# A change to a kernel

A Trainium2 kernel in Tile. Each change is traced through the code before it is run; then its result is given, and at the end why.

## The inputs

From the reference program:

~~~python
kernel_name = 'mk_conv_seq_d4_conv_nchw128_f8d26d'
~~~

The reference program's inputs, by name, type and shape:

~~~text
x: float32 [2, 128, 64, 64]
L0_conv_gn_w: float32 [128]
L0_conv_gn_b: float32 [128]
L0_conv_w_qkv: float32 [384, 128]
L0_conv_b_qkv: float32 [384]
L0_conv_w_proj: float32 [128, 128]
L0_conv_b_proj: float32 [128]
L1_conv_cv1_w: float32 [64, 128, 3, 3]
L1_conv_cv1_g: float32 [64]
L1_conv_cv1_b: float32 [64]
L1_conv_conv0_w: float32 [128, 64, 9, 9]
L1_conv_conv0_g: float32 [128]
L1_conv_conv0_b: float32 [128]
L1_conv_offx_w: float32 [18, 64, 3, 3]
L1_conv_offx_b: float32 [18]
L1_conv_offx_g: float32 [18]
L1_conv_offx_beta: float32 [18]
L1_conv_dscx_w: float32 [128, 64, 9]
L1_conv_dscx_b: float32 [128]
L1_conv_gnx_g: float32 [128]
L1_conv_gnx_b: float32 [128]
L1_conv_offy_w: float32 [18, 64, 3, 3]
L1_conv_offy_b: float32 [18]
L1_conv_offy_g: float32 [18]
L1_conv_offy_beta: float32 [18]
L1_conv_dscy_w: float32 [128, 64, 9]
L1_conv_dscy_b: float32 [128]
L1_conv_gny_g: float32 [128]
L1_conv_gny_b: float32 [128]
L1_conv_fuse_w: float32 [128, 384, 1, 1]
L1_conv_fuse_g: float32 [128]
L1_conv_fuse_b: float32 [128]
L2_conv_w1: float32 [128, 128, 3, 3]
L2_conv_b1: float32 [128]
L2_conv_w2: float32 [128, 128, 3, 3]
L2_conv_b2: float32 [128]
L3_conv_ln_w: float32 [128]
L3_conv_ln_b: float32 [128]
L3_conv_W_in: float32 [512, 128]
L3_conv_conv_w: float32 [256, 1, 4]
L3_conv_conv_b: float32 [256]
L3_conv_W_xp: float32 [40, 256]
L3_conv_W_dt: float32 [256, 8]
L3_conv_b_dt: float32 [256]
L3_conv_A_log: float32 [256, 16]
L3_conv_Dp: float32 [256]
L3_conv_W_out: float32 [128, 256]
L3_conv_W_fuse: float32 [128, 512]
L3_conv_b_fuse: float32 [128]
~~~

## The kernel

This version passes the check below. Parts that the changes do not touch are left out, as marked.

~~~python
from contextlib import ExitStack
import numpy as np
import concourse.bass as bass
import concourse.tile as tile
from concourse import mybir
from concourse.masks import make_identity
from concourse._compat import with_exitstack
F32 = mybir.dt.float32
F16 = mybir.dt.float16
BF16 = mybir.dt.bfloat16
F32R = mybir.dt.float32r
I32 = mybir.dt.int32
AF = mybir.ActivationFunctionType
ALU = mybir.AluOpType
AX = mybir.AxisListType
PSUM = bass.MemoryType.PSUM
P = 128
NB = 2
HW = 64
L = HW * HW
BLK = 512
NBLK = L // BLK
RB = BLK // HW
NH = 4
CH = P // NH
K9 = 9
KC = K9 // 2
HP = HW + 2
H8 = HW + 2 * KC
N_STATE = 16
DTR = 8
VEC = [
# ... lines 33 to 39 left out
VI = {n: i for i, n in enumerate(VEC)}
class Ctx:
    pass
def interior(g, b, r0=0, rows=HW):
    return g.xa[:, b, 1 + r0 : 1 + r0 + rows, 1 : 1 + HW]
def columns(g, b, w0, n):
    return g.xa[:, b, 1 : 1 + HW, 1 + w0 : 1 + w0 + n].rearrange("p h w -> p w h")
def img(t):
    return t.rearrange("p (r w) -> p r w", w=HW)
def vec(g, name):
    i = VI[name]
    return g.vecs[:, i : i + 1]
def group_affine(g, sm, ps_tile, mv, grp, gamma, beta, eps, unbias):
    nc = g.nc
    nc.tensor.matmul(ps_tile[:, 0:1], grp, mv[:, 0:1], start=True, stop=True)
    mg = sm.tile([P, 1], F32, name="ga_mg")
    nc.vector.tensor_copy(mg, ps_tile[:, 0:1])
    dm = sm.tile([P, 1], F32, name="ga_dm")
    nc.vector.tensor_sub(dm, mv[:, 0:1], mg)
    vt = sm.tile([P, 1], F32, name="ga_vt")
    nc.vector.scalar_tensor_tensor(vt, dm, dm, mv[:, 1:2], ALU.mult, ALU.add)
    nc.tensor.matmul(ps_tile[:, 1:2], grp, vt, start=True, stop=True)
    sd = sm.tile([P, 1], F32, name="ga_sd")
    nc.scalar.activation(sd, ps_tile[:, 1:2], AF.Sqrt, bias=eps, scale=unbias)
    rs = sm.tile([P, 1], F32, name="ga_rs")
    nc.vector.reciprocal(rs, sd)
    sc = sm.tile([P, 1], F32, name="ga_sc")
    nc.vector.tensor_mul(sc, rs, gamma)
    tm = sm.tile([P, 1], F32, name="ga_tm")
    nc.vector.tensor_mul(tm, mg, sc)
    sh = sm.tile([P, 1], F32, name="ga_sh")
    nc.vector.tensor_sub(sh, beta, tm)
    return sc, sh
def flat(ap):
    return ap.rearrange("p r w -> p (r w)")
def layer0(g, I):
    nc, tc = g.nc, g.tc
    with ExitStack() as ctx:
        w = ctx.enter_context(tc.tile_pool(name="l0w", bufs=1))
        dr = ctx.enter_context(tc.tile_pool(name="l0dr", bufs=1, space=bass.MemoryType.DRAM))
        wv = w.tile([P, P], F32, name="wv")
        nc.scalar.dma_start(wv, I["wvT"])
        wpt = w.tile([P, P], F32, name="wpt")
        nc.scalar.dma_start(wpt, I["wprojT"])
        wp3 = w.tile([96, NH, P], F32, name="wp3")
        nc.scalar.dma_start(wp3, I["wproj3"])
        flag = w.tile([1, 1], I32, name="flag")
        bo = w.tile([P, 1], F32, name="bo")
        q4 = [w.tile([P, L], F32, name=f"q4{i}") for i in range(2)]
        k4 = [w.tile([P, L // BLK, P], F32, name=f"k4{i}") for i in range(2)]
        qd = [dr.tile([P, L], F32, name=f"qd{b}") for b in range(NB)]
        kd = [dr.tile([P, L], F32, name=f"kd{b}") for b in range(NB)]
        v3 = [w.tile([P, L // P, NH, P], BF16, name=f"v3{b}") for b in range(NB)]
        with ExitStack() as pctx:
            pw = pctx.enter_context(tc.tile_pool(name="l0pw", bufs=1))
            sm = pctx.enter_context(tc.tile_pool(name="l0psm", bufs=2))
            cp = pctx.enter_context(tc.tile_pool(name="l0cp", bufs=3))
            psq = pctx.enter_context(tc.tile_pool(name="l0psq", bufs=3, space=PSUM))
            psg = pctx.enter_context(tc.tile_pool(name="l0psg", bufs=2, space=PSUM))
            wqk = pw.tile([P, 4, P], F32, name="wqk")
            nc.scalar.dma_start(wqk, I["wqkT"])
            grp = pw.tile([P, P], F32, name="grp")
            nc.scalar.dma_start(grp, I["grp_mod"])
            hsel = pw.tile([P, NH], F32, name="hsel")
            nc.scalar.dma_start(hsel, I["hsel"])
            top = pw.tile([P, NB, 2, NBLK], F32, name="top")
            cs = pw.tile([P, NBLK, 2, BLK], F32, name="cs")
            for k in range(NBLK):
                nc.scalar.dma_start(cs[:, k], I["cossin"][:, :, k * BLK : (k + 1) * BLK])
            bv = pw.tile([P, 1], F32, name="bv")
            nc.scalar.dma_start(bv, I["bv"].unsqueeze(1))
            pb = psg.tile([P, BLK], F32, name="pm")
# ... lines 112 to 115 left out
            def group_norm(b):
                st = sm.tile([P, NBLK, 6], F32, name="st")
                for k in range(NBLK):
                    nc.vector.bn_stats(st[:, k, :], interior(g, b, k * RB, RB).rearrange("p r w -> p r w"))
                mv = sm.tile([P, 2], F32, name="mv")
                nc.vector.bn_aggr(mv, st.rearrange("p k s -> p (k s)"))
                pg = psg.tile([P, BLK], F32, name="pm")
                n = float(P // 4 * L)
                sc, sh = group_affine(g, sm, pg, mv, grp, vec(g, "gn_w"), vec(g, "gn_b"), g.eps6, n / (n - 1.0))
                for k in range(NBLK):
                    xv = interior(g, b, k * RB, RB)
                    nc.scalar.activation(xv, xv, AF.Identity, bias=sh, scale=sc)
            def rotated(b, k, j):
                n1 = ("bq", "bk")[j]
                pq = psq.tile([P, 2, BLK], F32, name="pq")
                for i in range(2):
                    nc.tensor.matmul(pq[:, i, :], wqk[:, 2 * j + i, :], interior(g, b, k * RB, RB), start=True, stop=True)
                t1 = sm.tile([P, BLK], F32, name="rt1")
                nc.vector.scalar_tensor_tensor(t1, pq[:, 0, :], vec(g, n1), cs[:, k, 0, :], ALU.add, ALU.mult)
                t2 = sm.tile([P, BLK], F32, name="rt2")
                nc.vector.scalar_tensor_tensor(t2, pq[:, 1, :], vec(g, n1 + "s"), cs[:, k, 1, :], ALU.add, ALU.mult)
                t3 = cp.tile([P, BLK], F32, name="rt3")
# ... lines 138 to 142 left out
            def values(b, k):
                pv = psg.tile([P, BLK], F32, name="pm")
# ... lines 145 to 150 left out
                v32 = sm.tile([P, 4, NH, CH], F32, name="v32")
# ... lines 152 to 173 left out
            t4 = pw.tile([P, NB, 2], F32, name="t4")
            nc.vector.tensor_reduce(t4, top, AX.X, ALU.max)
            nc.vector.tensor_mul(t4, t4, t4)
            pn = psg.tile([P, BLK], F32, name="pm")
# ... lines 178 to 181 left out
            hn = pw.tile([1, NB, 2, NH], F32, name="hn")
            nc.vector.tensor_copy(hn.rearrange("p b j h -> p (b j h)"), pn[0:1, : NB * 2 * NH])
            pr = pw.tile([1, NB, NH], F32, name="pr")
            nc.vector.tensor_mul(pr, hn[:, :, 0, :], hn[:, :, 1, :])
            ok = pw.tile([1, NB, NH], F32, name="ok")
            nc.vector.tensor_scalar(ok, pr, 81.0, None, ALU.is_lt)
            okm = pw.tile([1, 1], F32, name="okm")
# ... lines 189 to 195 left out
def load_head(g, qd, kd, q4, k4, n):
    b, h = divmod(n, NH)
    rows = slice(h * CH, (h + 1) * CH)
    src = kd[b][rows, :].rearrange("p (j r m) -> p j r m", r=4, m=P)
    for r in range(4):
        g.nc.sync.dma_start(k4[n % 2][r * CH : (r + 1) * CH], src[:, :, r, :])
        g.nc.sync.dma_start(q4[n % 2][r * CH : (r + 1) * CH, :], qd[b][rows, :])
def attend(g, v3, wpt, bo, qd, kd, q4, k4):
    nc, tc = g.nc, g.tc
    NS = L // P
    GR = 2
    with ExitStack() as ctx:
        ap = ctx.enter_context(tc.tile_pool(name="l0ap", bufs=1))
        sm = ctx.enter_context(tc.tile_pool(name="l0asm", bufs=2))
        ep = ctx.enter_context(tc.tile_pool(name="l0ep", bufs=8))
        pss = ctx.enter_context(tc.tile_pool(name="l0pss", bufs=3, space=PSUM))
        psa = ctx.enter_context(tc.tile_pool(name="l0psa", bufs=2, space=PSUM))
        att = {}
        def scores(group):
            ps = pss.tile([P, GR, BLK], F32, name="ps")
            for i, (b, h, qb, kb) in enumerate(group):
                rows = slice((kb % 4) * CH, (kb % 4 + 1) * CH)
                nc.tensor.matmul(
                    ps[:, i, :], k4[h % 2][rows, kb // 4, :], q4[h % 2][rows, qb * BLK : (qb + 1) * BLK],
                    start=True, stop=True,
                )
            e = ep.tile([P, GR, BLK], F16, name="e16")
            n = len(group)
            nc.scalar.activation(e[:, :n, :], ps[:, :n, :], AF.Exp)
            return e
        acc = None
        def weigh(group, e):
            nonlocal acc
            for i, (b, h, qb, kb) in enumerate(group):
                if kb == 0:
                    acc = psa.tile([P, BLK], F32, name="acc")
                nc.tensor.matmul(acc, v3[b][:, kb, h, :], e[:, i, :], start=(kb == 0), stop=(kb == NS - 1))
                if kb == NS - 1:
                    normalise(b, h, qb, acc)
                    if h == NH - 1:
                        done.append((b, qb))
        def normalise(b, h, qb, acc):
            if qb == h == 0:
                att[b] = ap.tile([P, L], F32, name="att")
            rec = sm.tile([96, BLK], F32, name="rec")
# ... lines 241 to 243 left out
            parts = sm.tile([CH, 3, BLK], F32, name="parts")
# ... lines 245 to 251 left out
        def project(b, qb):
            pp = pss.tile([P, GR, BLK], F32, name="ps")
            nc.tensor.matmul(pp[:, 0, :], wpt, att[b][:, qb * BLK : (qb + 1) * BLK], start=True, stop=True)
            xv = interior(g, b, qb * RB, RB)
            nc.vector.scalar_tensor_tensor(xv, img(pp[:, 0, :]), bo, xv, ALU.add, ALU.add)
# ... lines 257 to 259 left out
        held, done = [], []
# ... lines 261 to 275 left out
def attend_any(g, v3, wp3, bo, qd, kd, q4):
    nc, tc = g.nc, g.tc
    NS = L // P
    with ExitStack() as ctx:
        big = ctx.enter_context(tc.tile_pool(name="l0big", bufs=1))
        sm = ctx.enter_context(tc.tile_pool(name="l0sm", bufs=2))
        at = ctx.enter_context(tc.tile_pool(name="l0at", bufs=2))
        pss = ctx.enter_context(tc.tile_pool(name="l0ps2", bufs=2, space=PSUM))
        pst = ctx.enter_context(tc.tile_pool(name="l0pst", bufs=2, space=PSUM))
        pso = ctx.enter_context(tc.tile_pool(name="l0pso", bufs=1, space=PSUM))
        id16 = big.tile([P, P], F16, name="id16")
        nc.vector.tensor_copy(id16, g.ident)
        for b in range(NB):
# ... lines 289 to 291 left out
            def scores(qt, h):
                rows = slice(h * CH, (h + 1) * CH)
                s16 = at.tile([P, L], F16, name="s16")
                mx = sm.tile([P, 4], F32, name="mx")
                for j in range(4):
                    ps = pss.tile([P, 2, BLK], F32, name="ps")
# ... lines 298 to 311 left out
                nm16 = sm.tile([P, 1], F16, name="nm16")
                with nc.allow_low_precision("the reference's softmax is in float16"):
                    nc.vector.tensor_reduce(nm16, mx, AX.X, ALU.max, negate=True)
                nm = sm.tile([P, 1], F32, name="nm")
                nc.vector.tensor_scalar(nm, nm16, 8.0, None, ALU.add)
                e16 = at.tile([P, L], F16, name="e16s")
                return s16, nm, e16
            for qt in range(NS):
                aT = sm.tile([96, NH, P], F32, name="aT")
                for h in range(NH):
                    s16, nm, e16 = scores(qt, h)
                    nc.scalar.activation(e16, s16, AF.Exp, bias=nm)
                    pt = at.tile([P, NS, P], F16, name="pt")
                    for j in range(4):
                        pp = pst.tile([P, 8, P], F16, name="pp")
# ... lines 327 to 330 left out
                    po = pso.tile([P, P], F32, name="po")
                    for s in range(NS):
                        nc.tensor.matmul(po, v3[b][:, s, h, :], pt[:, s, :], start=(s == 0), stop=(s == NS - 1))
                    rec = sm.tile([96, P], F32, name="recs")
# ... lines 335 to 337 left out
                pp = pso.tile([P, P], F32, name="pm")
# ... lines 339 to 342 left out
def layer1(g, I):
    nc, tc = g.nc, g.tc
    with ExitStack() as ctx:
        big = ctx.enter_context(tc.tile_pool(name="l1big", bufs=1))
        hz = big.tile([P, H8, H8], F32, name="hz")
        fw = big.tile([P, 3, P], F32, name="fw")
        nc.scalar.dma_start(fw, I["fuseT"])
        stem_and_wide(g, I, hz, fw)
        pp = ctx.enter_context(tc.tile_pool(name="l1p", bufs=1))
        grp = pp.tile([P, P], F32, name="grp1")
        nc.scalar.dma_start(grp, I["grp_div"])
        dsc = pp.tile([P, 2, P], F32, name="dsc")
        dsw = pp.tile([P, 2, KC, P], F32, name="dsw")
# ... lines 356 to 359 left out
        dr = ctx.enter_context(tc.tile_pool(name="l1dr", bufs=1, space=bass.MemoryType.DRAM))
        pos = dr.tile([64, L], F32, name="pos")
# ... lines 362 to 364 left out
def stem_and_wide(g, I, hz, fw):
    nc, tc = g.nc, g.tc
    RP = 16
    NP = HW // 2
    NQ = K9 // 3
    CW = (H8 - 2) // 2
    with ExitStack() as ctx:
        a = ctx.enter_context(tc.tile_pool(name="l1a", bufs=1))
        wk = ctx.enter_context(tc.tile_pool(name="l1awk", bufs=2))
        ps = ctx.enter_context(tc.tile_pool(name="l1ps", bufs=8, space=PSUM))
        cw = a.tile([P, 9, 64], F32, name="cw")
        nc.sync.dma_start(cw, I["cv1T"])
        w0 = a.tile([P, K9, NQ, 3, P], F32, name="w0")
# ... lines 378 to 385 left out
        w1 = a.tile([P, K9, NQ, P], F32, name="w1")
        comb = [a.tile([P, 2, HW, CW], F32, name=f"comb{i}") for i in range(3)]
# ... lines 388 to 390 left out
        def wide_weights(t0):
            g0, g1, g2 = (w0[:, t0 : t0 + 3, :, x, :] for x in range(3))
            u = w1[:, t0 : t0 + 3]
            nc.vector.tensor_add(u, g0, g2)
            nc.vector.tensor_add(u, u, g1)
            nc.vector.tensor_scalar(u, u, 0.5, None, ALU.mult)
            nc.vector.tensor_sub(g1, u, g1)
        def stem(k):
            r0 = k * RB
            pc = ps.tile([P, BLK], F32, name="m")
# ... lines 401 to 419 left out
        def product(m, x, b, k):
            half = slice(64 * b, 64 * b + 64)
            for dy in sorted(range(K9), key=lambda d: abs(d - KC)):
                i0, i1 = max(0, KC - dy - k * RP), min(RP, HW + KC - dy - k * RP)
                for q in range(NQ):
                    x0 = 3 * q + (x > 0)
                    r0 = k * RP + i0 + dy - KC
                    src = comb[(0, 1, 2, 0)[x]][half, x0 % 2, r0 : r0 + i1 - i0, x0 // 2 : x0 // 2 + NP]
                    w = w1[half, dy, q, :] if x == 1 else w0[half, dy, q, (0, 0, 1, 2)[x], :]
                    yield lambda m=m, w=w, src=src, i0=i0, i1=i1, f=(dy == KC and q == 0), l=(dy == 2 * KC and q == NQ - 1): (
                        nc.tensor.matmul(m[:, i0 * NP : i1 * NP], w, src, start=f, stop=l)
                    )
        def fuse(k, o):
            for b in range(NB):
                for h in range(2):
                    pf = ps.tile([P, BLK], F32, name="m")
                    nc.tensor.matmul(pf, fw[:, 0, :], flat(o[b][:, h * RB : (h + 1) * RB, :]), start=True, stop=True)
                    xv = interior(g, b, k * RP + h * RB, RB)
                    if h:
                        nc.scalar.copy(xv, img(pf))
                    else:
                        nc.vector.tensor_copy(xv, img(pf))
        with tc.manual_schedule():
# ... lines 443 to 447 left out
            for k in range(HW // RP):
                m, y, o = {}, {}, {}
                for n, x in enumerate((1, 2, 0, 3)):
                    for b in range(NB):
                        m[x, b] = ps.tile([P, BLK], F32, name="m")
# ... lines 453 to 455 left out
                    for b in range(NB):
                        if x == 1:
                            m1 = wk.tile([P, BLK], F32, name=f"m1{b}", bufs=1)
                            nc.scalar.copy(m1, m[1, b])
                            y[b] = [wk.tile([P, BLK], F32, name=f"y{i}{b}") for i in range(2)]
# ... lines 461 to 464 left out
                        else:
# ... lines 466 to 468 left out
                            if x == 0:
                                o[b] = wk.tile([P, RP, HW], F32, name=f"o{b}", bufs=1)
# ... lines 471 to 478 left out
def offsets(g, I, hz, pos):
    nc, tc = g.nc, g.tc
    with ExitStack() as ctx:
        a = ctx.enter_context(tc.tile_pool(name="l1o", bufs=1))
        sm = ctx.enter_context(tc.tile_pool(name="l1osm", bufs=2))
        ps = ctx.enter_context(tc.tile_pool(name="l1ops", bufs=2, space=PSUM))
        ow = a.tile([P, 9, 64], F32, name="ow")
        nc.scalar.dma_start(ow, I["offT"])
        ov = a.tile([P, 3], F32, name="ov")
        cmat = a.tile([P, 64], F32, name="cmat")
        grid = a.tile([P, NBLK // 2, BLK], F32, name="grid")
# ... lines 490 to 494 left out
        ob = a.tile([P, 1], F32, name="ob")
        nc.vector.scalar_tensor_tensor(ob, ov[:, 0:1], ov[:, 1:2], ov[:, 2:3], ALU.mult, ALU.add)
        yt = a.tile([64, L], F32, name="yt")
        def conv(k):
            pc = ps.tile([P, BLK], F32, name="pc")
            for t in range(9):
                dy, dx = divmod(t, 3)
                x0 = KC - 1 + dx
                for e in range(2):
                    y0 = (k + e) * RB + KC - 1 + dy
                    nc.tensor.matmul(
                        pc[64 * e : 64 * e + 64, :], ow[:, t, :], hz[:, y0 : y0 + RB, x0 : x0 + HW],
                        start=(t == 0), stop=(t == 8),
                    )
            return pc
        def place(k, pc):
            th = sm.tile([P, BLK], F32, name="th")
            nc.scalar.activation(th, pc, AF.Tanh, bias=ob, scale=ov[:, 0:1])
            pu = ps.tile([P, BLK], F32, name="pu")
# ... lines 514 to 516 left out
            y0 = sm.tile([P, BLK], F32, name="y0")
# ... lines 518 to 537 left out
def snakes(g, ctx, hz, pos, dsc, dsw, grp, fw):
    nc, tc = g.nc, g.tc
    CN = 4
    NT = KC
    FAR = KC + 1
    NCH = (HW + NT - 1 + CN - 1) // CN
    RING = 16
    sm = ctx.enter_context(tc.tile_pool(name="l1sm", bufs=2))
    om = ctx.enter_context(tc.tile_pool(name="l1om", bufs=3))
    bp = ctx.enter_context(tc.tile_pool(name="l1b", bufs=1))
    wk = ctx.enter_context(tc.tile_pool(name="l1wk", bufs=4))
    psb = ctx.enter_context(tc.tile_pool(name="l1psb", bufs=2, space=PSUM))
    psf = ctx.enter_context(tc.tile_pool(name="l1psf", bufs=4, space=PSUM))
    psa = ctx.enter_context(tc.tile_pool(name="l1psa", bufs=1, space=PSUM))
    lines = bp.tile([P, RING // CN, CN, 64], F32, name="lines")
    feat = bp.tile([P, NB, RING, NT, HW], F32, name="feat")
    oraw = bp.tile([P, NB, L], F32, name="oraw")
    hats = {}
    later = []
    sf = sm.tile([P, NB, NBLK, 6], F32, name="st2", bufs=1)
    def transposed(di, n):
        if di > 1 or n >= HW // CN:
            return
        pt = psb.tile([P, BLK], F32, name="pb")
        v = pt[:, : CN * 64].rearrange("p (i c) -> p i c", c=64)
        for i in range(CN):
            u = n * CN + i + KC
            for b in range(NB):
                half = slice(64 * b, 64 * b + 64)
                line = hz[half, KC : KC + HW, u] if di == 0 else hz[half, u, KC : KC + HW]
                nc.tensor.matmul(v[half, i, :], line, g.ident[half, half], start=True, stop=True)
        nc.scalar.mul(lines[:, n % (RING // CN)], v, -1.0)
    def positions(di, m):
        if di > 1:
            return
        hats[di, m] = wk.tile([P, 2, NT, CN, HW], F32, name="hats")
        for b in range(NB):
            for x in range(2):
                o = (32 * di + 9 * b + FAR * x) * L + m * CN * HW
                src = pos.rearrange("r x -> (r x)")[o : o + NT * (L - HW)].rearrange("(t x) -> t x", x=L - HW)
                nc.sync.dma_start(
                    hats[di, m][64 * b : 64 * b + 64, x].rearrange("p t i h -> p t (i h)"),
                    src[:, : CN * HW].partition_broadcast(64),
                )
    def hat(di, m):
        if di < 2:
            v = hats[di, m].rearrange("p x t i h -> p (x t i h)")
            nc.scalar.activation(v, v, AF.Abs, bias=vec(g, "npixel"))
            nc.vector.tensor_scalar(v, v, 1.0, 0.0, ALU.subtract, ALU.min)
    def sample(di, m, i):
        pf = [psf.tile([P, 2, NT, HW], F32, name="pf") for b in range(NB)]
# ... lines 589 to 615 left out
    def convolve(di, j, st):
        acc = [psa.tile([P, RB, HW], F32, name=f"acd{b}") for b in range(NB)]
# ... lines 618 to 642 left out
    def affine(di, st):
        mv = sm.tile([P, NB, 2], F32, name="mv1")
# ... lines 645 to 647 left out
        pg = psb.tile([P, BLK], F32, name="pb")
        nc.tensor.matmul(pg[:, 0:NB], grp, mv[:, :, 0], start=True, stop=True)
        t = [sm.tile([P, NB], F32, name=f"af{i}") for i in range(5)]
# ... lines 651 to 662 left out
    def share(di, b, j, c):
        v = {}
        def silu():
            v["o"] = om.tile([P, BLK], F32, name="osil2")
            src = oraw[:, b, j * BLK : (j + 1) * BLK]
            nc.scalar.activation(v["o"], src, AF.Silu, bias=c[1][:, b : b + 1], scale=c[0][:, b : b + 1])
            v["p"] = psb.tile([P, BLK], F32, name="pb")
            nc.tensor.matmul(v["p"], fw[:, 1 + di, :], v["o"], start=True, stop=True)
        def add():
            v["f"] = columns(g, b, j * RB, RB) if di == 0 else interior(g, b, j * RB, RB)
            nc.vector.tensor_add(v["f"], v["f"], img(v["p"]))
            if di == 1:
                nc.scalar.activation(v["f"], v["f"], AF.Silu, bias=vec(g, "fuse_b"), scale=vec(g, "fuse_g"))
        def stats():
            if di == 1:
                nc.vector.bn_stats(sf[:, b, j, :], v["f"].rearrange("p r w -> p r w"))
                if j == NBLK - 1:
                    gate_stats(g, sm, b, sf[:, b])
        return silu, add, stats
    def in_turn(blocks):
        turns = []
        for n in range(len(blocks) + 2):
            turns.append([blocks[n - k][k] for k in range(3) if 0 <= n - k < len(blocks)])
        return turns
    with tc.manual_schedule():
# ... lines 688 to 692 left out
        for n in range(2 * NCH):
            di, m = divmod(n, NCH)
            if m == 0:
                st = sm.tile([P, NB, NBLK, 6], F32, name="st1")
# ... lines 697 to 705 left out
            if n == NCH:
                c = affine(0, st0)
                later = in_turn([share(0, b, j, c) for j in range(NBLK) for b in range(NB)])
            for _ in range(3):
                if later:
                    for f in later.pop(0):
                        f()
        c = affine(1, st)
        later = in_turn([share(1, b, j, c) for b in range(NB) for j in range(NBLK)])
        for fs in later:
            for f in fs:
                f()
def gate_stats(g, sm, b, st):
    nc = g.nc
    mv = sm.tile([P, 2], F32, name="mv2")
    nc.vector.bn_aggr(mv, st.rearrange("p k s -> p (k s)"))
    nc.vector.tensor_scalar(g.stat[:, b, 0:1], mv[:, 0:1], -1.0, None, ALU.mult)
    den = sm.tile([P, 1], F32, name="den")
    nc.vector.tensor_scalar(den, mv[:, 1:2], 4.0 * L / (L - 1.0), 4.0e-4, ALU.mult, ALU.add)
    nc.vector.reciprocal(g.stat[:, b, 1:2], den)
def gate(g, b, r0, rows, e, xr, eng):
    nc = g.nc
    nc.sync.dma_start(xr, g.xs[b][:, r0 * HW : (r0 + rows) * HW])
    fu = interior(g, b, r0, rows)
    nc.scalar.activation(img(e), fu, AF.Square, bias=g.stat[:, b, 0:1])
    nc.scalar.activation(e, e, AF.Sigmoid, bias=g.half, scale=g.stat[:, b, 1:2])
    nc.vector.tensor_mul(img(e), img(e), fu)
    eng.tensor_add(fu, img(xr), img(e))
def pair_weights(g, I, pool, stage):
    nc = g.nc
    g.pw = []
    for n, scale in ((1, 1.0), (2, 1.0 / 3.0)):
        raw = stage.tile([P, 3, 3, P], F32, name=f"raw{n}")
        nc.scalar.dma_start(raw.rearrange("p y x o -> p (y x) o"), I[f"w{n}T"])
        u = pool.tile([P, 3, 4, P], F32, name=f"u{n}")
# ... lines 741 to 747 left out
def layer2(g, I):
    nc, tc = g.nc, g.tc
    RP = 16
    NP = HW // 2
    with ExitStack() as ctx:
        a = ctx.enter_context(tc.tile_pool(name="l2a", bufs=1))
        wk = ctx.enter_context(tc.tile_pool(name="l2wk", bufs=2))
        ps = ctx.enter_context(tc.tile_pool(name="l2ps", bufs=8, space=PSUM))
        b23 = a.tile([P, 1], F32, name="b23")
        nc.vector.tensor_scalar(b23, vec(g, "b2"), 1.0 / 3.0, None, ALU.mult)
        v = [[a.tile([P, 4, HP, NP], F32, name=f"v{j}{b}") for b in range(NB)] for j in range(2)]
# ... lines 759 to 762 left out
        mid = [a.tile([P, RP, HP], F32, name=f"mid{i}") for i in range(2)]
# ... lines 764 to 766 left out
        def combine(dst, k, src):
            o = dst[:, :, 1 + k * RP : 1 + (k + 1) * RP, :]
            d = [src[:, :, i : i + 2 * NP - 1 : 2] for i in range(4)]
            nc.vector.tensor_add(o[:, 1], d[1], d[2])
            nc.vector.tensor_sub(o[:, 2], d[2], d[1])
            nc.gpsimd.tensor_sub(o[:, 0], d[0], d[2])
            nc.gpsimd.tensor_sub(o[:, 3], d[1], d[3])
        def gated(b, k):
            if g.gates:
                t = v[1][1][:, k, 1:65, :].rearrange("p r i -> p (r i)")
                gate(g, b, k * RP, RP, t[:, :1024], t[:, 1024:], nc.gpsimd if b else nc.vector)
        def image_rows(b, k):
            return g.xa[:, b, 1 + k * RP : 1 + (k + 1) * RP, :]
        def block(step, j, b, k):
            m = {}
            for x in (1, 2, 0, 3):
                m[x] = ps.tile([P, BLK], F32, name="m")
# ... lines 784 to 789 left out
            m1 = wk.tile([P, BLK], F32, name="m1")
            nc.scalar.activation(m1, m[1], AF.Identity, bias=vec(g, "b1") if j == 0 else b23)
            y = [wk.tile([P, BLK], F32, name=f"y{i}") for i in range(2)]
# ... lines 793 to 812 left out
        NK = HW // RP
# ... lines 814 to 825 left out
def layer3(g, I, out):
    nc, tc = g.nc, g.tc
    NJ = 4
    ND = 3
    NNG = N_STATE // NJ
    HB = 3
    with ExitStack() as ctx:
        a = ctx.enter_context(tc.tile_pool(name="l3a", bufs=1))
        dr = ctx.enter_context(tc.tile_pool(name="l3dr", bufs=2, space=bass.MemoryType.DRAM))
        psd = ctx.enter_context(tc.tile_pool(name="l3psd", bufs=3, space=PSUM))
        psb = ctx.enter_context(tc.tile_pool(name="l3psb", bufs=2, space=PSUM))
        psy = ctx.enter_context(tc.tile_pool(name="l3psy", bufs=1, space=PSUM))
        psm = ctx.enter_context(tc.tile_pool(name="l3psm", bufs=2, space=PSUM))
        winz = a.tile([P, 2, P], F32, name="winz")
        nc.sync.dma_start(winz, I["winzT"])
        wxp = a.tile([P, 2, 40], F32, name="wxp")
        nc.sync.dma_start(wxp, I["wxpT"])
        wdt = a.tile([40, 2, P], F32, name="wdt")
        nc.sync.dma_start(wdt[32:40], I["wdtT"])
        am = a.tile([P, 2, 4, NNG], F32, name="am")
        nc.sync.dma_start(am, I["alog4"])
        onesm = a.tile([P, P], F32, name="onesm")
        nc.vector.memset(onesm, 1.0 / P)
        mt = a.tile([P, 2, 4, P], F32, name="mt")
        wcs = a.tile([P, 2, 4, P], F32, name="wcs")
        with ExitStack() as sctx:
            st = sctx.enter_context(tc.tile_pool(name="l3st", bufs=1))
            wout = st.tile([P, 2, P], F32, name="wout")
            nc.sync.dma_start(wout, I["wout"])
            wfu = st.tile([P, 4, P], F32, name="wfu")
            nc.sync.dma_start(wfu, I["wfuseT"])
            for hf in range(2):
                pw = psb.tile([P, BLK], F32, name="pbc")
                nc.tensor.matmul(pw, wout[:, hf, :], wfu.rearrange("p d o -> p (d o)"), start=True, stop=True)
                nc.vector.tensor_copy(mt[:, hf].rearrange("p d o -> p (d o)"), pw)
            winx = st.tile([P, 2, P], F32, name="winx")
            nc.sync.dma_start(winx, I["winX"])
            for hf in range(2):
                pw = psb.tile([P, BLK], F32, name="pbc")
                for s in range(4):
                    ws = st.tile([P, P], F32, name="ws", bufs=2)
# ... lines 867 to 869 left out
        d4 = ctx.enter_context(tc.tile_pool(name="l3d4", bufs=2))
        wk = ctx.enter_context(tc.tile_pool(name="l3wk", bufs=4))
        up = ctx.enter_context(tc.tile_pool(name="l3u", bufs=2))
        ck = ctx.enter_context(tc.tile_pool(name="l3ck", bufs=2))
        sel = a.tile([4 * N_STATE, 2 * NNG, NJ, 32], F32R, name="sel")
# ... lines 875 to 879 left out
        less = a.tile([2 * N_STATE, 32], F32R, name="less")
        nc.vector.tensor_scalar(less, g.ident[0:32, 0:32], -1.0, None, ALU.mult)
        fold = a.tile([P, 32], F32, name="fold")
        for j in range(NJ):
            nc.vector.tensor_copy(fold[32 * j : 32 * j + 32], g.ident[32 * j : 32 * j + 32, 32 * j : 32 * j + 32])
        ddp = a.tile([P, 2, P], F32, name="ddp")
        for hf in range(2):
            nc.vector.tensor_scalar(ddp[:, hf, :], g.ident, vec(g, f"dp_{hf}"), None, ALU.mult)
        hl = a.tile([P, 2, NNG, 4, 1], F32, name="hl")
        xns = [a.tile([P, HW + 2 * HB, HW], F32, name=f"xn{b}") for b in range(NB)]
        N = {}
        def ln_mean(b, k):
            N[k, "mean"] = psm.tile([P, BLK], F32, name="pm3")
            nc.tensor.matmul(N[k, "mean"], onesm, interior(g, b, k * RB, RB), start=True, stop=True)
        def ln_square(b, k):
            if b == 0:
                t = wk.tile([P, 4, BLK], F32, name="db")
                N[k, "xc"], N[k, "sq"] = t[:, 0, :], t[:, 1, :]
            else:
                N[k, "xc"] = ck.tile([P, BLK], F32, name="xc", bufs=1)
                N[k, "sq"] = ck.tile([P, BLK], F32, name="sq", bufs=1)
            xc = N[k, "xc"]
            nc.vector.tensor_sub(img(xc), interior(g, b, k * RB, RB), img(N[k, "mean"]))
            nc.scalar.activation(N[k, "sq"], xc, AF.Square)
        def ln_var(b, k):
            N[k, "var"] = psm.tile([P, BLK], F32, name="pm3")
            nc.tensor.matmul(N[k, "var"], onesm, N[k, "sq"], start=True, stop=True)
        def ln_scale(b, k):
            nc.scalar.activation(N[k, "sq"], N[k, "var"], AF.Ln, bias=g.eps5)
            nc.scalar.activation(N[k, "sq"], N[k, "sq"], AF.Exp, scale=-0.5)
            nc.gpsimd.tensor_mul(N[k, "xc"], N[k, "xc"], N[k, "sq"])
        def ln_store(b, k):
            xn = xns[b]
            nc.scalar.activation(
                flat(xn[:, HB + k * RB : HB + (k + 1) * RB, :]), N[k, "xc"], AF.Identity, bias=vec(g, "ln_b"), scale=vec(g, "ln_w")
            )
        def columns_halo(b):
            xn = xns[b]
            top, bot = xn[:, 0:HB, :], xn[:, HB + HW :, :]
            nc.gpsimd.tensor_copy(top[:, :, 1:], xn[:, HW : HW + HB, : HW - 1])
            nc.gpsimd.memset(top[:, :, 0:1], 0.0)
            nc.gpsimd.tensor_copy(bot[:, :, : HW - 1], xn[:, HB : 2 * HB, 1:])
            nc.gpsimd.memset(bot[:, :, HW - 1 :], 0.0)
        def rows_halo(b):
            nc.gpsimd.memset(xns[b][:, HB - 1, HW - HB :], 0.0)
            nc.gpsimd.memset(xns[b][:, HB + HW, :HB], 0.0)
        dirs = ((2, True, False), (3, True, True), (0, False, False), (1, False, True))
        blocks = [
            (b, nd, c)
            for b in range(NB)
            for nd in range(4)
            for c in (range(NBLK - 1, -1, -1) if dirs[nd][2] else range(NBLK))
        ]
        NBK = len(blocks)
        S = {}
        def window(blk, shift):
            b, nd, c = blk
            xn = xns[b]
            if dirs[nd][1]:
                r0 = HB - shift
                return xn[:, r0 : r0 + HW, c * RB : (c + 1) * RB].rearrange("p h w -> p w h")
            f0 = HB * HW + c * BLK - shift
            return flat(xn)[:, f0 : f0 + BLK]
        def shaped(blk, t):
            return img(t) if dirs[blk[1]][1] else t
        def conv(i, hf):
            blk = blocks[i]
            sgn = -1 if dirs[blk[1]][2] else 1
            pu = S[i]["pu", hf] = psm.tile([P, BLK], F32, name="pm3")
            for s in range(4):
                nc.tensor.matmul(shaped(blk, pu), wcs[:, hf, s, :], window(blk, sgn * s), start=(s == 0), stop=(s == 3))
        def conv_silu(i):
            u = S[i]["u"] = up.tile([P, 2, BLK], F32, name="u")
            for hf in range(2):
                nc.scalar.activation(u[:, hf, :], S[i].pop(("pu", hf)), AF.Silu, bias=vec(g, f"cb_{hf}"))
            nc.scalar.preload_act_table_set("natural_log_exp_and_others")
        def zproj(i):
            S[i]["pz"] = []
            for hf in range(2):
                pz = psm.tile([P, BLK], F32, name="pm3")
                nc.tensor.matmul(shaped(blocks[i], pz), winz[:, hf, :], window(blocks[i], 0), start=True, stop=True)
                S[i]["pz"].append(pz)
        def zproj_silu(i):
            z = S[i]["z"] = up.tile([P, 2, BLK], F32, name="z")
            for hf, pz in enumerate(S[i].pop("pz")):
                nc.scalar.activation(z[:, hf, :], pz, AF.Silu)
            nc.scalar.preload_act_table_set("natural_log_exp_and_others")
        def xproj(i):
            S[i]["px"] = px = psm.tile([P, BLK], F32, name="pm3")
            for hf in range(2):
                nc.tensor.matmul(px[:40, :], wxp[:, hf, :], S[i]["u"][:, hf, :], start=(hf == 0), stop=(hf == 1))
        def xproj_copy(i):
            px = S[i].pop("px")
            S[i]["xd"] = ck.tile([40, BLK], F32, name="xd", bufs=1)
            nc.scalar.copy(S[i]["xd"], px[:40, :])
            bc = S[i]["bc"] = ck.tile([4 * N_STATE, BLK], F32R, name="bc")
            nc.scalar.copy(bc[0:32], px[0:32, :])
        def bc_store(i):
            S[i]["bx"] = dr.tile([2 * N_STATE, BLK], F32, name="bx")
            nc.sync.dma_start(S[i]["bx"], S[i]["xd"][: 2 * N_STATE])
        def xproj_rest(i):
            pl = S[i]["pl"] = psm.tile([P, BLK], F32, name="pm3")
            for hf in range(2):
                nc.tensor.matmul(pl[:32, :], wxp[:, hf, 0:32], S[i]["u"][:, hf, :], start=(hf == 0), stop=False)
            nc.tensor.matmul(pl[:32, :], less, S[i]["bc"][0:32], start=False, stop=True)
        def rest_copy(i):
            nc.scalar.copy(S[i]["bc"][32:64], S[i].pop("pl")[0:32, :])
        def delta(i, hf):
            pdt = S[i]["pdt", hf] = psm.tile([P, BLK], F32, name="pm3")
            nc.tensor.matmul(pdt, wdt[32:40, hf, :], S[i]["xd"][32:40], start=True, stop=True)
        def softplus(i, hf):
            pdt = S[i].pop(("pdt", hf))
            dd = S[i]["dd", hf] = ck.tile([P, 2, BLK], F32, name="dd")
            nc.scalar.activation(dd[:, 1, :], pdt, AF.Abs, bias=vec(g, f"bdt_{hf}"))
            nc.scalar.activation(dd[:, 0, :], pdt, AF.Relu, bias=vec(g, f"bdt_{hf}"))
            nc.scalar.activation(dd[:, 1, :], dd[:, 1, :], AF.Exp, scale=-1.0)
            nc.scalar.activation(dd[:, 1, :], dd[:, 1, :], AF.Ln, bias=g.one)
        def spread(i, hf):
            s_ = S[i]
            dd = s_["dd", hf]
            nc.gpsimd.tensor_add(dd[:, 0, :], dd[:, 0, :], dd[:, 1, :])
            nc.gpsimd.tensor_mul(dd[:, 1, :], dd[:, 0, :], s_["u"][:, hf, :])
        def spread_store(i, hf):
            S[i]["dx", hf] = dr.tile([P, 2, BLK], F32, name="dx")
            nc.sync.dma_start(S[i]["dx", hf], S[i].pop(("dd", hf)))
        def spread_load(i, hf):
            s_ = S[i]
            dx = s_.pop(("dx", hf))
            dd4 = d4.tile([P, 2, 4, BLK], F32, name="dd4")
            for x in range(2):
                src = dx[:, x, :].rearrange("(q c) t -> c q t", c=32)
                for j in range(NJ):
                    nc.sync.dma_start(dd4[32 * j : 32 * j + 32, x], src)
            s_["d4", hf] = dd4
        def weights(k):
            i, hf, ng = groups[k]
            pb = psb.tile([P, BLK], F32, name="pbc")
            nc.tensor.matmul(pb, sel[:, ng].rearrange("p j c -> p (j c)"), S[i]["bc"], start=True, stop=True)
            G[k] = {"pb": pb}
        def copies(i, x, ng):
            t = S[i][x, ng] = ck.tile([P, BLK], F32, name=f"{x}4_{ng}", bufs=1)
            r0 = NJ * ng + (N_STATE if x == "c" else 0)
            for j in range(NJ):
                nc.sync.dma_start(t[32 * j : 32 * j + 32], S[i]["bx"][r0 + j].partition_broadcast(32))
        def db_dve(k):
            i, hf, ng = groups[k]
            x, n = G[k], ND
            x["db"] = wk.tile([P, 4, BLK], F32, name="db")
            nc.vector.tensor_tensor(
                x["db"][:, :n, :], x.pop("pb").unsqueeze(1).to_broadcast([P, n, BLK]), S[i]["d4", hf][:, 1, :n, :], ALU.mult
            )
        def db_pool(k):
            i, hf, ng = groups[k]
            x, n = G[k], ND
            nc.gpsimd.tensor_tensor(
                x["db"][:, n:, :], S[i]["b", ng].unsqueeze(1).to_broadcast([P, 4 - n, BLK]), S[i]["d4", hf][:, 1, n:, :], ALU.mult
            )
        def expo(k, q):
            i, hf, ng = groups[k]
            da = psd.tile([P, BLK], F32, name="da")
            nc.scalar.activation(da, S[i]["d4", hf][:, 0, q, :], AF.Exp, scale=am[:, hf, q, ng : ng + 1])
            G[k]["da", q] = da
        def scan(k, q):
            i, hf, ng = groups[k]
            d0, d1 = G[k].pop(("da", q)), G[k]["db"][:, q, :]
            if dirs[blocks[i][1]][2]:
                d0, d1 = d0[:, ::-1], d1[:, ::-1]
            first = i % NBLK == 0
            nc.vector.tensor_tensor_scan(d1, d0, d1, 0.0 if first else hl[:, hf, ng, q, :], ALU.mult, ALU.add)
        def keep(k, h):
            i, hf, ng = groups[k]
            last = 0 if dirs[blocks[i][1]][2] else BLK - 1
            qs = slice(2 * h, 2 * h + 2)
            nc.scalar.copy(hl[:, hf, ng, qs], G[k]["db"][:, qs, last : last + 1])
        def cmul(k, h):
            i, hf, ng = groups[k]
            v = G[k]["db"][:, 2 * h : 2 * h + 2, :]
            nc.gpsimd.tensor_mul(v, v, S[i]["c", ng].unsqueeze(1).to_broadcast([P, 2, BLK]))
        def sums(k):
            i, hf, ng = groups[k]
            if ng == 0:
                py = S[i]["y", hf] = psy.tile([P, BLK], F32, name="py")
                nc.tensor.matmul(py, ddp[:, hf, :], S[i]["u"][:, hf, :], start=True, stop=False)
            for q in range(4):
                nc.tensor.matmul(
                    S[i]["y", hf][32 * q : 32 * q + 32, :], fold, G[k]["db"][:, q, :],
                    start=False, stop=(ng == NNG - 1),
                )
            del G[k]
        def gate(i, hf):
            s_ = S[i]
            gt = s_["gt", hf] = ck.tile([P, BLK], F32, name="gt")
            nc.vector.tensor_tensor(gt, s_.pop(("y", hf)), s_["z"][:, hf, :], ALU.mult)
        def project(i):
            b, nd, c = blocks[i]
            s_ = S[i]
            pf = s_["pf"] = psm.tile([P, BLK], F32, name="pm3")
            s_["xv"] = columns(g, b, c * RB, RB) if dirs[nd][1] else interior(g, b, c * RB, RB)
            nc.tensor.matmul(img(pf), g.ident, s_["xv"], start=True, stop=False)
            for hf in range(2):
                nc.tensor.matmul(pf, mt[:, hf, dirs[nd][0], :], s_["gt", hf], start=False, stop=(hf == 1))
        def finish(i):
            b, nd, c = blocks[i]
            s_ = S.pop(i)
            if nd == 0:
                nc.scalar.activation(s_["xv"], img(s_["pf"]), AF.Identity, bias=vec(g, "b_fuse"))
            elif nd < 3:
                nc.scalar.copy(s_["xv"], img(s_["pf"]))
            else:
                res = ck.tile([P, BLK], F32, name="sq", bufs=1)
                nc.scalar.copy(res, s_["pf"])
                nc.sync.dma_start(out[b, :, c * BLK : (c + 1) * BLK], res)
        groups = [(i, hf, ng) for i in range(NBK) for hf in range(2) for ng in range(NNG)]
        G = {}
        def begin(i):
            if i < NBK:
                S[i] = {}
                if i % (4 * NBLK) == 0:
                    columns_halo(blocks[i][0])
                if i % (4 * NBLK) == 2 * NBLK:
                    rows_halo(blocks[i][0])
                conv(i, 0)
        def front_act(i, slot):
            if i < NBK:
                if slot == 0:
                    conv_silu(i)
                elif slot == 1:
                    xproj_copy(i)
                elif slot == 2:
                    softplus(i, 0)
                elif slot == 3:
                    softplus(i, 1)
                elif slot == 4:
                    rest_copy(i)
                elif slot == 5:
                    zproj_silu(i)
        def transfers(i, slot):
            if i < NBK:
                if slot == 2:
                    bc_store(i)
                elif slot == 4:
                    spread_store(i, 0)
                elif slot == 5:
                    spread_load(i, 0)
                    spread_store(i, 1)
            if slot == 0 and i - 1 < NBK:
                spread_load(i - 1, 1)
            for x, ahead in (("b", 3), ("c", 1)):
                j, ng = divmod(8 * (i - 1) + slot + ahead, 8)
                if ng < NNG and 0 < j < NBK:
                    copies(j, x, ng)
        def front_pe(i, slot):
            if i < NBK:
                if slot == 1:
                    xproj(i)
                elif slot == 2:
                    delta(i, 0)
                elif slot == 3:
                    delta(i, 1)
                elif slot == 4:
                    xproj_rest(i)
                elif slot == 5:
                    zproj(i)
            if i + 1 < NBK:
                if slot == 6:
                    begin(i + 1)
                elif slot == 7:
                    conv(i + 1, 1)
        def front_pool(i, slot):
            if i < NBK:
                if slot in (3, 4):
                    spread(i, slot - 3)
        LN = {6: ln_mean, 7: ln_square, 8: ln_var, 9: ln_scale, 10: ln_store}
        def next_norm(i, slot):
            for j, s in ((i, slot), (i - 1, slot + 8)):
                b, k = divmod(j, 4 * NBLK)
                k -= 4 * NBLK - 2 - NBLK
                if j >= 0 and b + 1 < NB and 0 <= k < NBLK and s in LN:
                    LN[s](b + 1, k)
        with tc.manual_schedule():
# ... lines 1160 to 1162 left out
            for t in range(NBLK + 1):
                for s in LN:
                    if 0 <= t - s // 8 < NBLK:
                        LN[s](0, t - s // 8)
            begin(0)
            conv(0, 1)
            for slot in range(8):
                front_pe(0, slot)
                front_act(0, slot)
                front_pool(0, slot)
            bc_store(0)
            for hf in range(2):
                spread_store(0, hf)
            spread_load(0, 0)
            for ng in range(NNG):
                copies(0, "b", ng)
                copies(0, "c", ng)
            weights(0)
            weights(1)
            db_dve(0)
            db_pool(0)
            units = [(k, q) for k in range(len(groups)) for q in range(4)]
            AHEAD = 2
            for u in range(AHEAD):
                expo(*units[u])
            for k in range(len(groups) + 6):
# ... lines 1189 to 1193 left out
                if k + 2 < len(groups):
                    weights(k + 2)
                for q in range(4):
                    if 4 * k + q + AHEAD < len(units):
# ... lines 1198 to 1207 left out
                if more:
                    db_dve(k + 1)
                    db_pool(k + 1)
                if ended:
                    cmul(k - 1, 1)
                front_pe(i + 1, slot)
                front_act(i + 1, slot)
                front_pool(i + 1, slot)
                if i >= 1 and i <= NBK:
                    if slot == 3:
                        project(i - 1)
                    elif slot == 4:
                        finish(i - 1)
                if live:
# ... lines 1222 to 1227 left out
def body(ctx, tc, I, out, layers=(0, 1, 2, 3), dump=None):
# ... lines 1229 to 1231 left out
    keep = ctx.enter_context(tc.tile_pool(name="keep", bufs=1))
    g.xa = keep.tile([P, NB, HP, HP], F32, name="xa")
# ... lines 1234 to 1240 left out
    g.vecs = keep.tile([P, len(VEC)], F32, name="vecs")
    nc.scalar.dma_start(g.vecs, I["vecs"])
    g.ident = keep.tile([P, P], F32, name="ident")
    make_identity(nc, g.ident)
    cst = keep.tile([P, 4], F32, name="cst")
# ... lines 1246 to 1250 left out
    with tc.tile_pool(name="l2w", bufs=1) as pool:
        with tc.tile_pool(name="l2stage", bufs=1) as stage:
            pair_weights(g, I, pool, stage)
        dr = ctx.enter_context(tc.tile_pool(name="dr", bufs=1, space=bass.MemoryType.DRAM))
        g.xs = [dr.tile([P, L], F32, name=f"xs{b}") for b in range(NB)]
        g.stat = pool.tile([P, NB, 2], F32, name="stat")
# ... lines 1257 to 1261 left out
        elif 1 in layers:
            with tc.tile_pool(name="l1g", bufs=1) as gp:
                t = gp.tile([P, 2, L], F32, name="t")
# ... lines 1265 to 1271 left out
def _constants():
# ... lines 1273 to 1279 left out
    sign = np.tile(np.array([-1.0, 1.0], np.float32), P // 2)[:, None]
# ... lines 1281 to 1318 left out
    for hf in range(2):
# ... lines 1320 to 1353 left out
def kernel(**inputs):
    import concourse.bacc as bacc
    from concourse.bass_utils import run_bass_kernel_spmd
    nc = bacc.Bacc("TRN2", target_bir_lowering=False, num_devices=1)
    arrays, aps = {}, {}
    for name, a in _arrays(inputs).items():
        arrays[f"in_{name}"] = a
        aps[name] = nc.dram_tensor(f"in_{name}", a.shape, mybir.dt.from_np(a.dtype), kind="ExternalInput").ap()
    out = nc.dram_tensor("out_0", (NB, P, L), F32, kind="ExternalOutput").ap()
# ... lines 1363 to 1367 left out
~~~

## The check

Each version is built for the chip and then run in the instruction-level simulator with its race detector on. The run must end, and the outputs must be finite and agree with the reference within bounds. A version can fail by a data race, a semaphore race, a deadlock, NaN or inf, wrong values, a read of memory that it has not written, or a refusal by the build. The simulator fills memory that was never written with NaN and refuses most reads of bytes that still belong to an earlier tile. Tile gives a tile its slot at its first write; tiles of one tag take their slots in the order in which the code first writes them, while other ready work may be reordered; a deadlock over slots is found when the kernel is built.

## Change 1, to the kernel above

~~~diff
--- before.py
+++ after.py
@@ -923,7 +923,7 @@
         def rows_halo(b):
             nc.gpsimd.memset(xns[b][:, HB - 1, HW - HB :], 0.0)
             nc.gpsimd.memset(xns[b][:, HB + HW, :HB], 0.0)
-        dirs = ((2, True, False), (3, True, True), (0, False, False), (1, False, True))
+        dirs = ((0, False, False), (2, True, False), (3, True, True), (1, False, True))
         blocks = [
             (b, nd, c)
             for b in range(NB)
@@ -1094,10 +1094,10 @@
         def begin(i):
             if i < NBK:
                 S[i] = {}
-                if i % (4 * NBLK) == 0:
+                if i % (4 * NBLK) in (0, 3 * NBLK):
+                    rows_halo(blocks[i][0])
+                if i % (4 * NBLK) == NBLK:
                     columns_halo(blocks[i][0])
-                if i % (4 * NBLK) == 2 * NBLK:
-                    rows_halo(blocks[i][0])
                 conv(i, 0)
         def front_act(i, slot):
             if i < NBK:
@@ -1160,27 +1160,34 @@
             tc.keep_in_program_order(nc.scalar.preload_act_table_set("natural_log_exp_and_others"))
             nc.scalar.activation(am, am, AF.Exp)
             nc.vector.tensor_scalar(am, am, -1.0, None, ALU.mult)
-            for t in range(NBLK + 1):
+            for t in range(NBLK + 2):
+                slot = t - 2
+                if slot == 6:
+                    for k in range(2):
+                        weights(k)
+                    db_dve(0)
+                    db_pool(0)
+                if slot >= 0:
+                    front_pe(0, slot)
+                    front_act(0, slot)
+                    front_pool(0, slot)
+                if slot == 1:
+                    bc_store(0)
+                elif slot in (3, 4):
+                    spread_store(0, slot - 3)
+                    if slot == 3:
+                        spread_load(0, 0)
+                        copies(0, "b", 0)
+                        copies(0, "c", 0)
                 for s in LN:
                     if 0 <= t - s // 8 < NBLK:
                         LN[s](0, t - s // 8)
-            begin(0)
-            conv(0, 1)
-            for slot in range(8):
-                front_pe(0, slot)
-                front_act(0, slot)
-                front_pool(0, slot)
-            bc_store(0)
-            for hf in range(2):
-                spread_store(0, hf)
-            spread_load(0, 0)
-            for ng in range(NNG):
+                if t == 1:
+                    begin(0)
+                    conv(0, 1)
+            for ng in range(1, NNG):
                 copies(0, "b", ng)
                 copies(0, "c", ng)
-            weights(0)
-            weights(1)
-            db_dve(0)
-            db_pool(0)
             units = [(k, q) for k in range(len(groups)) for q in range(4)]
             AHEAD = 2
             for u in range(AHEAD):
~~~

### Trace

1. The hunks, in order.
 - `dirs`: the row-forward entry `(0, False, False)` moves to nd 0, the two column entries to nd 1 and nd 2; nd 3 is still `(1, False, True)`. It touches `blocks`, `window`, `xv` views and the `mt` index.
 - `begin`: `rows_halo` at i % 32 in (0, 24), `columns_halo` at i % 32 == 8. It touches halo rows of `xns[b]`.
 - Prologue: the LN loop runs t = 0..9 and carries block 0's front stages with slot = t - 2. It touches tags `pm3` (2 PSUM slots), `db` (4), `pbc` (2), `bc`, `xd`, `dd`, `bx`, `dx`, `dd4`.
 - After the loop: `copies` for ng 1..3 only; the final `weights`, `db_dve`, `db_pool` calls are removed.

2. Direction order. `blocks` gives nd 0: c = 0..7, nd 1: 0..7, nd 2: 7..0, nd 3: 7..0. Is any code tied to the old position of a direction? `finish` uses `nd == 0` for the `b_fuse` bias, `nd < 3` for a copy, and else stores `out[b, :, c * BLK : (c + 1) * BLK]`. The store needs row order, and nd 3 is still a row direction. The bias enters once per position, because nd 0 covers all 64 rows. `project` takes `mt[:, hf, dirs[nd][0], :]`, so the matrix follows the entry. `scan` starts from 0.0 at `i % NBLK == 0`, and `keep` chooses its end by `dirs[...][2]`. The sum per pixel has the same four terms in another order, so only fp32 rounding moves.

3. Halos. Row forward reads `f0 = HB * HW + c * BLK - shift` with shift 0..3; at c = 0 that reaches row 2, columns 61..63, which `rows_halo` zeroes at i = 0. Column forward (i = 8..15) reads rows 0..2, and column reverse (i = 16..23) reads rows 67..69. `columns_halo` at i = 8 writes all of both: `top[:, :, 1:]` plus `top[:, :, 0:1]`, and likewise `bot`. It copies rows 64..66 and 3..5, which are interior and long stored by then.
 Row reverse (i = 24..31) reads row 67, columns 0..2, after `rows_halo` at i = 24 has zeroed them again. Could a late read of the old halo suffer? conv(7, 1) is issued at `front_pe(6, 7)` and conv(23, 1) at `front_pe(22, 7)`, each before the rewrite, and Tile tracks write-after-read on `xns`. `zproj` uses shift 0 and reads no halo. For batch 1 the same pattern falls at i = 32, 40 and 56.

4. LN trips. `s // 8` is 0 for mean and square, 1 for var, scale and store.
 - t = 0: mean(0), square(0).
 - t = 1: mean(1), square(1), var(0), scale(0), store(0); then `begin(0)`, `conv(0, 1)`.
 - t = 5: mean(5), square(5), var(4) to store(4).
 - t = 8: var(7), scale(7), store(7). t = 9: none.
 Does conv(0) read rows not yet normalised? Block 0 covers flat offsets 189..703, which is row 2's tail and rows 3..10. store(0) writes `HB + 0 : HB + 8`, rows 3..10, and `rows_halo` supplies the tail inside `begin(0)` ahead of conv. Conv(1) runs at t = 8 and t = 9 and reads rows 10..18, stored at t = 1 and t = 2. No unwritten byte is read here; the same would not hold for a column window, which spans all rows, and that is why the reorder matters.

5. Does a projection change `xa` before LN reads it? `project` runs only in the main loop, after t = 9. For batch 1, `next_norm` works on j = 22..29, and nothing writes `g.xa[:, 1]` before block 32's projection. This holds under the new direction order too.

6. Front stages of block 0, producers against readers:
 - t = 2: `conv_silu` reads `pu` of t = 1.
 - t = 3: `xproj`, `xproj_copy` write `xd` and `bc[0:32]`; then `bc_store(0)`.
 - t = 4: delta(0, 0), softplus(0, 0).
 - t = 5: delta and softplus for hf 1, `spread(0, 0)`; then `spread_store(0, 0)`, `spread_load(0, 0)`, `copies` b0 and c0 from `bx`.
 - t = 6: `xproj_rest`, `rest_copy` write `bc[32:64]`; `spread(0, 1)`, then `spread_store(0, 1)`.
 - t = 7: zproj, zproj_silu.
 - t = 8: `weights(0)`, `weights(1)`, `db_dve(0)`, `db_pool(0)`, then `begin(1)`.
 Each name in `S[0]` is set before use: `"bc"` is complete at t = 6 and read at t = 8; `"d4", 0` and `"b", 0` are set at t = 5. `"dx", 1` remains for `spread_load(i - 1, 1)` in `transfers`. The call sites there are in left-out lines, but the key exists as before.

7. Tag `pm3`, two slots, shared now between LN and the front. Can an allocation wait on a release that comes later? pu(0,0) and pu(0,1) at t = 1 are both read at t = 2 by `conv_silu`, which is written ahead of mean(2). px, the two pdt and pl are each read by ACT in their own trip ahead of that trip's mean. At t = 7 pz, pz follow square(6) and scale(5), which released the earlier pair, and `zproj_silu` precedes mean(7).

8. The tight place is t = 8: pu(1,0) takes a slot and stays live until `conv_silu(1)` in the main loop; var(7) takes the other; scale(7) reads it and releases it; pu(1,1) at t = 9 then needs that slot. A strict rotation would aim at pu(1,0)'s slot and wait for `conv_silu(1)` in the main loop. Tile allocates from a pool of free slots, so pu(1,1) gets var(7)'s slot once the Ln read ends. That ACT instruction waits only on var(7)'s matmul, issued before conv(1,1). No cycle forms.

9. Other tags. `db`: eight LN tiles, then group 0's tile at t = 8. LN(7) alone is unfinished then, since store(6) was written at t = 7, so the other three of four slots become free. `pbc`: two weights tiles, the first read by `db_dve(0)`. `dd` two, `bx` one, `dx` two, `dd4` one, `xd` one: none exceeds its `bufs`. On the sync queue every DMA waits on work written earlier, so nothing blocks behind itself.

10. Activation tables. Silu now runs between LN's Ln and Exp. The Trainium skill's ScalarE page states that a function outside the active set gives wrong values without a fault, and that a back-end pass normally loads the needed set. `conv_silu` and `zproj_silu` also end with `preload_act_table_set("natural_log_exp_and_others")`, ahead of the next Ln. Instructions stay in written order under `manual_schedule`, so LN meets its set.

11. PSUM access. The Trainium skill's PSUM page warns of collisions when two engines meet in one bank and quadrant. Every `pm3` tile is [P, 512] fp32, exactly one bank, so LN and conv tiles never share one, and Tile orders reuse. No GpSimd instruction gained a PSUM operand: `spread`, `rows_halo` and `db_pool` are SBUF only.

12. Weighing. No missing producer, stale halo or slot cycle was found. The riskiest new access is conv(0) reading `xns[0]` while later LN blocks are unwritten; it is closed by `store(0)` covering rows 3..10 and by `rows_halo` in `begin(0)`. Second is `pm3` at t = 8 and 9, closed by free-slot allocation. The forecast is a pass, with a slot deadlock at build as the residual risk.

Verdict before the run: it passes the check (chance of passing: 86 in 100).

### Result

The version passed the check. It also gave the right result on a Trainium2 chip.

## Why change 1 passed

A near version deadlocked:

~~~text
DeadlockException: Deadlock detected!
Tile pm3_40817 (needed by I-40818, InstMatmult from kernel.py::893) is waiting for a slot of tag 'pm3' (without tag= or offset=, a tile's tag is its name) of pool 'l3psm' (bufs=2); all of that tag's slots are held by pm3_40807, pm3_40812.
If the tiles on a line above must be live at the same time, raise bufs= for their tag or give some of them another tag.
  line 1370, in kernel: with tile.TileContext(nc) as tc:
~~~

From that version to this one:

~~~diff
--- before.py
+++ after.py
@@ -1162,10 +1162,4 @@
             nc.vector.tensor_scalar(am, am, -1.0, None, ALU.mult)
             for t in range(NBLK + 2):
-                for s in LN:
-                    if 0 <= t - s // 8 < NBLK:
-                        LN[s](0, t - s // 8)
-                if t == 1:
-                    begin(0)
-                    conv(0, 1)
                 slot = t - 2
                 if slot == 6:
@@ -1186,4 +1180,10 @@
                         copies(0, "b", 0)
                         copies(0, "c", 0)
+                for s in LN:
+                    if 0 <= t - s // 8 < NBLK:
+                        LN[s](0, t - s // 8)
+                if t == 1:
+                    begin(0)
+                    conv(0, 1)
             for ng in range(1, NNG):
                 copies(0, "b", ng)
~~~

The likeliest break was the two slots of tag `pm3`. At t = 1, after LN's mean(1) and var(0), `begin(0)` and `conv(0, 1)` put two `pu` tiles in both slots. Only `conv_silu(0)`, slot 0 of the trip t = 2, frees them. In this version `front_act(0, slot)` stands ahead of `for s in LN:`, so the release is written before mean(2) asks for a slot.

The near version has the LN loop first. At t = 2 mean(2) needs a slot while both are held, and `conv_silu(0)` comes later in the trip. On ACT it also follows `ln_scale` for block 1, whose var(1) comes after mean(2): a cycle.

The message fits: by their spacing pm3_40807 and pm3_40812 are the `pu` tiles, since only `conv` writes a `pm3` tile with four matmuls. Four matmuls each leave 40808 to 40811 and 40813 to 40816, and the waiting tile pm3_40817 with I-40818 is then mean(2): line 893, which the message names, is the matmul of `ln_mean`, counted from the marked left-out lines.

The rule comes from the check's text and the message: tiles of one tag are first written in code order, and a third waits while both slots are held. The data order also holds: `dirs` now starts with a row direction, so block 0 needs only rows 3 to 10 from `ln_store` block 0, plus the zeroed end of row 2.

The trace in hindsight. The forecast was right. Step 7 decided it: `conv_silu` reads both `pu` tiles "ahead of mean(2)", the very order that the near version reverses. Step 12 named t = 8 and 9 as the `pm3` risk; the near version shows t = 2 to be the place that broke.

Step 10 is false in "Silu now runs between LN's Ln and Exp": those two stand on adjacent lines of `ln_scale`. In written order Silu falls between scale(0) and scale(1) at t = 2 and between scale(5) and scale(6) at t = 7.

Step 8's conclusion that no cycle forms is settled for this build, since the kernel was built. Step 10's written order under `manual_schedule` rested on a guess, which the near version's deadlock supports, since `conv_silu(0)` was otherwise ready to free the slots; step 6 noted the left-out calls of `transfers`.

To carry over. When stages that share a two-slot PSUM tag are interleaved in one loop under `manual_schedule`, check for each trip that, where both slots are held, the readers freeing at least one of the two held tiles do not wait, through their data or the written order on their engine, for the next tile of that tag.
